# A change to a kernel

A Trainium2 kernel in raw Bass. Each change is traced through the code before it is run; then its result is given, and at the end why.

## The inputs

From the reference program:

~~~python
kernel_name = 'mk_cond_resid_d1_seqx_r2_6b83ad'
~~~

The reference program's inputs, by name, type and shape:

~~~text
x: float32 [16, 512, 512]
itok_BxS_0_999: int32 [16, 512]
itok_BxS_0_4: int32 [16, 512]
cond_512: float32 [16, 256]
cond_64: float32 [16, 64]
fside_Bx32_0: float32 [16, 32]
mask_BxS_ik0: int32 [16, 512]
L0_cond_pw_g: float32 [500, 512]
L0_cond_pw_b: float32 [500, 512]
L0_cond_cp_g: float32 [5, 512]
L0_cond_cp_b: float32 [5, 512]
L0_cond_tm_g: float32 [5, 512]
L0_cond_tm_b: float32 [5, 512]
L0_cond_ms_g: float32 [3, 512]
L0_cond_ms_b: float32 [3, 512]
L0_cond_mem_W1: float32 [256, 512]
L0_cond_mem_b1: float32 [512]
L0_cond_mem_W2: float32 [512, 512]
L0_cond_mem_b2: float32 [512]
L0_cond_mem_g: float32 [512]
L0_cond_mem_be: float32 [512]
L0_cond_noi_W1: float32 [64, 512]
L0_cond_noi_b1: float32 [512]
L0_cond_noi_W2: float32 [512, 512]
L0_cond_noi_b2: float32 [512]
L0_cond_noi_g: float32 [512]
L0_cond_noi_be: float32 [512]
L0_cond_res_W1: float32 [32, 512]
L0_cond_res_b1: float32 [512]
L0_cond_res_W2: float32 [512, 512]
L0_cond_res_b2: float32 [512]
L0_cond_res_g: float32 [512]
L0_cond_res_be: float32 [512]
L0_cond_int_W1: float32 [3072, 512]
L0_cond_int_b1: float32 [512]
L0_cond_int_W2: float32 [512, 512]
L0_cond_int_b2: float32 [512]
L0_cond_int_g: float32 [512]
L0_cond_int_be: float32 [512]
L0_cond_aw: float32 [6]
~~~

## The kernel

This version passes the check below. Parts that the changes do not touch are left out, as marked.

~~~python
from contextlib import ExitStack
import numpy as np
import concourse.bass as bass
from concourse import mybir
from concourse.alu_op_type import AluOpType as ALU
BATCHES, TOKENS, D = 16, 512, 512
P = 128
TT = TOKENS // P
FT = D // P
KT = 4 * FT
PAIRS = KT // 2
SLOTS = 4
STAGE = 6
EPS = 1e-5
NETS = 3
NR = NETS * 32
ORDER = [("x", f) for f in range(FT)]
for _f in range(FT):
    ORDER += [("t", _f), ("s", _f)]
# ... lines 20 to 25 stand in the diff
    ACT = mybir.ActivationFunctionType
# ... lines 27 to 30 left out
    with ExitStack() as ctx:
        def sb(name, shape, dt=f32):
            return ctx.enter_context(nc.sbuf_tensor(name, shape, dt))
        def sem(name):
            return ctx.enter_context(nc.semaphore(name))
# ... lines 36 to 38 left out
        xc = sb("xc", [P, FT, TOKENS])
        stats_bc = sb("stats_bc", [P, P, 2, TT])
        r_sb = sb("r_sb", [P, TT, D])
        cat_hi = sb("cat_hi", [P, SLOTS, 2, TOKENS], f32r)
        with ExitStack() as before:
            v_ring = before.enter_context(nc.sbuf_tensor("v_ring", [P, SLOTS, 2, TOKENS], f32))
        cat_lo = sb("cat_lo", [P, SLOTS, 2, TOKENS], f32r)
        with ExitStack() as prologue:
            def scratch(name, shape, dt=f32):
                return prologue.enter_context(nc.sbuf_tensor(name, shape, dt))
# ... lines 49 to 57 left out
        w1_hi = sb("w1_hi", [P, KT, D], f32r)
        with ExitStack() as before:
            w1_raw = before.enter_context(nc.sbuf_tensor("w1_raw", [P, KT, D], f32))
        w1_lo = sb("w1_lo", [P, KT, D], f32r)
        with ExitStack() as before:
            keep = before.enter_context(nc.sbuf_tensor("keep", [P, NETS * FT, D], f32))
# ... lines 64 to 67 left out
        class_tab = sb("class_tab", [P, 2, D], f32r)
        with ExitStack() as before:
            net_b2 = before.enter_context(nc.sbuf_tensor("net_b2", [NR, D], f32))
        class_bias = sb("class_bias", [P, D], f32r)
        onehot = sb("onehot", [P, TOKENS], f32r)
        scaled = sb("scaled", [P, TOKENS], f32r)
        ids_sb = sb("ids_sb", [P, TOKENS], i32)
# ... lines 75 to 77 left out
        row_ids = sb("row_ids", [P, BATCHES * 2 * TT], i32)
# ... lines 79 to 84 left out
        xmv = sb("xmv", [P, TT, 2])
        xve = sb("xve", [P, TT])
        xrs = sb("xrs", [P, TT])
        x_pack = sb("x_pack", [P, 2, 2, TT])
        split = sb("split", [P, 2, TT])
# ... lines 90 to 98 left out
        net_g = sb("net_g", [NR, D])
        nst = sb("nst", [P, 6])
        nmv = sb("nmv", [P, 2])
        nrs = sb("nrs", [P, 2])
        def part(name, *dims):
            at, n = small_at[name]
            v = small_sb[:, at:at + n]
# ... lines 106 to 112 stand in the diff
        hid_ps = ctx.enter_context(nc.psum_tensor("hid_ps", [P, FT, D], f32))
        made_ps = ctx.enter_context(nc.psum_tensor("made_ps", [P, 2, TOKENS], f32))
        o_ps = ctx.enter_context(nc.psum_tensor("o_ps", [P, 2, D], f32))
        last_ps = [made_ps[:, 0, :], made_ps[:, 1, :], o_ps[:, 0, :], o_ps[:, 1, :]]
        mean_on, dev_on = v_ring[:, 3, 1, :], [cat_lo[:, 2, i, :] for i in range(2)]
        sel_all, sel_dev = v_ring[:, 3, 0, 2 * P:3 * P], [cat_lo[:, 3, 0, i * P:(i + 1) * P] for i in range(2)]
        dev_ps, mean_ps = o_ps[:, 0, :], o_ps[:, 1, :]
        small_in = sem("small_in")
        rows_bc_in = sem("rows_bc_in")
        row_ids_in = sem("row_ids_in")
        net_rows_in = sem("net_rows_in")
# ... lines 124 to 129 stand in the diff
        dve_used = sem("dve_used")
# ... lines 131 to 136 left out
        dve_chain = sem("dve_chain")
        sum_begun = sem("sum_begun")
        sum_done = sem("sum_done")
        sum_hi_done = sem("sum_hi_done")
        sum_lo_done = sem("sum_lo_done")
        tab_hi_done = sem("tab_hi_done")
# ... lines 143 to 149 stand in the diff
        net_rs = sem("net_rs")
        m_rows = sem("m_rows")
        net_turned = sem("net_turned")
        mT_ready = sem("mT_ready")
        batch_summed = sem("batch_summed")
        batch_rows = sem("batch_rows")
        batch_turned = sem("batch_turned")
# ... lines 157 to 162 stand in the diff
        stored = [sem(f"stored{t}") for t in range(TT)]
# ... lines 164 to 169 left out
        xrs_done = sem("xrs_done")
# ... lines 171 to 179 stand in the diff
        yrs_done = sem("yrs_done")
# ... lines 181 to 183 left out
        xaggr = sem("xaggr")
        x_lo_done = sem("x_lo_done")
        centred = sem("centred")
        onehot_ready = sem("onehot_ready")
        scaled_ready = sem("scaled_ready")
# ... lines 189 to 202 left out
        x_hi_done = sem("x_hi_done")
# ... lines 204 to 209 left out
        used = sem("used")
# ... lines 211 to 222 left out
        tiles = []
        def add(tensor, row, rows=P):
# ... lines 225 to 227 left out
        NET = [add(W1s[0], c * P) for c in range(2)] + [add(W1s[n], 0, W1s[n].shape[0]) for n in (1, 2)]
        NETW2 = [add(W2s[n], k * P) for k in range(FT) for n in range(NETS)]
        W2 = [add(int_W2, k * P) for k in range(FT)]
        PE_TILES = NET + NETW2
# ... lines 232 to 234 left out
        def count(order, n):
            return order.index(n) + 1
# ... lines 237 to 245 left out
        def slot(n):
            return n % SLOTS
        block = ctx.enter_context(nc.Block())
        @block.sync
        def _(sp):
            def load_x(b):
                wait(sp, ymul, TT * b)
                sp.dma_start(x_sb[:, :, :], x_v[b]).then_inc(x_in, 16)
            def load_ids(b):
                wait(sp, onehot_ready, b)
                wait(sp, scaled_ready, b)
                sp.dma_start(ids_sb[:, :], ids[b]).then_inc(ids_in, 16)
# ... lines 258 to 265 stand in the diff
                wait(sp, centred, FT * b)
                wait(sp, scaled_ready, b)
                for v in range(2):
                    sp.dma_start(stats_bc[64 * v:64 * v + 64, :, :, :].rearrange("q p s t -> q (p s t)"),
# ... lines 270 to 274 left out
            def stage_load(n):
                src, rows_in_tile = tiles[n]
                if n >= STAGE:
                    released(sp, n - STAGE)
                sp.dma_start(stage[n % STAGE][0:rows_in_tile, :], src).then_inc(stage_in[n % STAGE], 16)
            def mod_load(i):
                kind, f = ORDER[i]
# ... lines 282 to 304 stand in the diff
            stage_load(NETW2[1])
            for i, v in enumerate((net_b2[:, :], net_g[:, :], net_be)):
                sp.dma_start(v, net_vecs[:, i, :]).then_inc(net_rows_in, 16)
# ... lines 308 to 344 left out
        def _(pool):
            def rstd(stat_sem, stat_count, ve, ve_sem, rs, rs_sem, mv, cols, nth):
                pool.wait_ge(stat_sem, stat_count)
                pool.tensor_tensor(ve[:, cols], mv[:, cols, 1], eps_col[:, cols], ALU.add).then_inc(ve_sem, 1)
                pool.wait_ge(ve_sem, nth)
# ... lines 350 to 371 stand in the diff
                    wait(pool, rows_in[t], 16 * b)
                pool.nop(nofuse=True)
                pool.tensor_copy(path_now[:, :], row_ids[:, bass.ds(b * 2 * TT, TT)]).then_inc(path_ready, 1)
# ... lines 375 to 399 left out
            def add_x(b, t):
# ... lines 401 to 415 stand in the diff
            pool.memset(eps_col[:, :], EPS).then_inc(half_ready, 1)
            pool.memset(split_by[:, :], 4097.0).then_inc(half_ready, 1)
            pool.memset(net_hidT[:, :, :], 0.0).then_inc(cols_cleared, 1)
            pool.memset(mT[:, :, :], 0.0).then_inc(cols_cleared, 1)
# ... lines 420 to 439 stand in the diff
            for t in range(TT):
# ... lines 441 to 443 left out
            for t in range(TT):
                y_rstd(0, t)
            def chunk(b, first=False, last=False):
                if first:
                    x_rstd(b + 1)
                    net_rstd()
                if not last:
                    path_ids(b + 1)
                    gather(b + 1, 0)
                    gather(b + 1, 1)
# ... lines 454 to 494 left out
            pool.tensor_tensor(scaled[32:33, :], b2_bc[32:33, :], scaled[32:33, :].bitcast(f32),
                               ALU.subtract).then_inc(b2_ready, 1)
            pool.wait_ge(b2_ready, 1)
            for t in range(TT):
                out_rstd(BATCHES - 1, t)
# ... lines 500 to 506 stand in the diff
                act.activation(w1_hi[:, k, :], w1_raw[:, k, :], ACT.Copy).then_inc(sum_hi_done, 1)
            def w_high(i):
                j = SOURCE[ORDER[i][0]]
                act.wait_ge(mod_in[i - FT], 16)
                act.activation(w1_hi[:, i, :], w1_raw[:, i, :], ACT.Copy, scale=w_mix[:, j:j + 1]).then_inc(act_used, 1)
            def w2_high(k):
                if k == 0:
# ... lines 514 to 527 stand in the diff
                act.wait_ge(v_done, FT * b + j + 1)
                act.activation(cat_hi[:, slot(TS0 + j), :, :], v_ring[:, slot(TS0 + j), :, :], ACT.Copy).then_inc(ts_hi_done, 1)
            def h_high(b, i):
                act.wait_ge(filled, 6 * b + FT + i + 1)
                act.wait_ge(used, 6 * b + 3 + i)
                act.activation(cat_hi[:, slot(H0 + i), :, :], made_ps[:, :, :], ACT.Copy).then_inc(h_hi_done, 1)
# ... lines 534 to 537 left out
            def hidden(b, h):
                act.wait_ge(hid_done, FT * b + h + 1)
                wait(act, second_done, TT * b)
                act.activation(z_sb[:, h, :], hid_ps[:, h, :], ACT.Silu,
                               bias=batch_bias[:, h, bass.ds(b, 1)]).then_inc(z_done, 1)
# ... lines 543 to 587 stand in the diff
                for h in range(FT):
# ... lines 589 to 620 left out
        def _(dve):
            def link(ins):
                links[0] += 1
                ins.then_inc(dve_chain, 1)
                dve.wait_ge(dve_chain, links[0])
            def x_stats(b, t):
                if t == 0:
                    dve.wait_ge(x_in, 16 * (b + 1))
                dve.bn_stats(xst[:, t, :], x_sb[:, t, :]).then_inc(xstat, 1)
                dve.wait_ge(xstat, TT * b + t + 1)
                dve.nop(nofuse=True)
                dve.bn_aggr(xmv[:, t, :], xst[:, t, :]).then_inc(xaggr, 1)
# ... lines 633 to 639 left out
            def centre(b):
                dve.wait_ge(x_lo_done, 2 * (b + 1))
                stats_here(b)
                mean = stats_bc[:, :, 0, :].rearrange("q p t -> q t p").unsqueeze(1).to_broadcast([P, FT, TT, P])
                v = xc[:, :, :].rearrange("q f (t p) -> q f t p", t=TT)
                dve.tensor_tensor(v, v, mean, ALU.subtract).then_inc(centred, FT)
            def centre_tile(f):
# ... lines 647 to 652 stand in the diff
                    dve.wait_ge(biased, FT - 1)
                    dve.wait_ge(hid_done, 1)
# ... lines 655 to 665 stand in the diff
                                         ids_sb[:, :].rearrange("q (t p) -> q t p", t=TT), cls_val[:, 0:1],
                                         stats_bc[:, :, 1, :].rearrange("q p t -> q t p"),
                                         ALU.is_equal, ALU.mult).then_inc(scaled_ready, 1)
            def ts_mult(b, j):
                dve.wait_ge(filled, 6 * b + j + 1)
                if j == 0 or (isinstance(b, int) and b == 0):
                    dve.wait_ge(centred, FT * b + (j + 1 if isinstance(b, int) and b == 0 else FT))
                if j < 2:
                    wait(dve, hid_done, FT * b)
                else:
                    dve.wait_ge(used, 6 * b + j - 1)
                dve.tensor_tensor(v_ring[:, slot(TS0 + j), :, :], made_ps[:, :, :],
                                  xc[:, j:j + 1, :].to_broadcast([P, 2, TOKENS]), ALU.mult).then_inc(v_done, 1)
            def ts_low(b, j):
                dve.wait_ge(ts_hi_done, FT * b + j + 1)
                dve.tensor_tensor(cat_lo[:, slot(TS0 + j), :, :], v_ring[:, slot(TS0 + j), :, :],
                                  cat_hi[:, slot(TS0 + j), :, :].bitcast(f32), ALU.subtract).then_inc(ts_lo_done, 1)
            def h_low(b, i):
                dve.wait_ge(h_hi_done, 2 * b + i + 1)
                dve.tensor_tensor(cat_lo[:, slot(H0 + i), :, :], made_ps[:, :, :],
                                  cat_hi[:, slot(H0 + i), :, :].bitcast(f32), ALU.subtract).then_inc(h_lo_done, 1)
# ... lines 687 to 692 left out
            def y_add(b, t):
                n = TT * b + t + 1
                dve.wait_ge(ymul, n)
                dve.scalar_tensor_tensor(y_sb[:, t, :], y_sb[:, t, :], xrs[:, t:t + 1], pw_rows[:, t, D:2 * D],
                                         ALU.mult, ALU.add).then_inc(yadd, 1)
                dve.wait_ge(yadd, n)
                dve.bn_stats(yst[:, t, :], y_sb[:, t, :]).then_inc(ystat, 1)
                dve.wait_ge(ystat, n)
                dve.nop(nofuse=True)
                dve.bn_aggr(ymv[:, t, :], yst[:, t, :]).then_inc(yaggr, 1)
            def y_norm(b, t):
                n = TT * b + t + 1
                dve.wait_ge(yaggr, n)
                dve.wait_ge(class_rows_in[t], 16 * (b + 1))
                dve.scalar_tensor_tensor(y_sb[:, t, :], y_sb[:, t, :], ymv[:, t, 0:1], pw_rows[:, t, 0:D],
                                         ALU.subtract, ALU.mult).then_inc(yscaled, 1)
# ... lines 709 to 751 left out
            def out_sum(b, t):
# ... lines 753 to 756 left out
                dve.scalar_tensor_tensor(r_sb[:, t, :], o_sb[:, t % 2, :], frs[:, t:t + 1], be_bc,
                                         ALU.mult, ALU.add).then_inc(out_ready, 1)
# ... lines 759 to 783 stand in the diff
                    dve.wait_ge(sum_done, 2 * k + j)
            def w_low(i):
                n, j = MOD[i - FT], SOURCE[ORDER[i][0]]
                dve.wait_ge(act_used, count(ACT_TILES, n))
                dve.scalar_tensor_tensor(w1_lo[:, i, :], w1_raw[:, i, :], w_mix[:, j:j + 1],
                                         w1_hi[:, i, :].bitcast(f32), ALU.mult, ALU.subtract).then_inc(dve_used, 1)
            def w2_low(k):
                n = W2[k]
                dve.wait_ge(act_used, count(ACT_TILES, n))
                dve.tensor_tensor(w2_lo[:, k, :], stage[n % STAGE], w2_hi[:, k, :].bitcast(f32),
                                  ALU.subtract).then_inc(dve_used, 1)
            def class_columns():
# ... lines 796 to 800 left out
                for cols, at, shift in groups:
                    for base in (HI, AGAIN):
                        dve.tensor_copy(cols[:, :, base + at:base + at + 5], shift).then_inc(cols_ready, 1)
                dve.wait_ge(cols_ready, 6)
                for cols, at, shift in groups:
                    dve.tensor_tensor(cols[:, :, LO + at:LO + at + 5], shift,
# ... lines 807 to 814 stand in the diff
            def nets_stats():
                dve.wait_ge(pe_used, count(PE_TILES, NETW2[-1]))
                dve.wait_ge(net_rows_in, 16 * 3)
                link(dve.tensor_tensor(net_h[:, :], o_ps[0:NR, 0, :], net_b2[:, :], ALU.add))
                link(dve.bn_stats(nst[0:NR, :], net_h[:, :]))
# ... lines 820 to 829 stand in the diff
                for n in range(NETS):
# ... lines 831 to 839 stand in the diff
                    dve.tensor_scalar(batch_bias[:, h, :], o_ps[:, 0, h * BATCHES:(h + 1) * BATCHES],
                                      ib1_cols[:, h:h + 1], None, ALU.add).then_inc(batch_bias_ready, 1)
            links = [0]
            dve.wait_ge(small_in, 16)
# ... lines 844 to 846 left out
            link(dve.reduce_sum(w_tmp[:, 2:3], w_mix, AX.X))
            link(dve.reciprocal(w_tmp[:, 3:4], w_tmp[:, 2:3]))
            dve.tensor_scalar(w_mix, w_mix, w_tmp[:, 3:4], None, ALU.mult).then_inc(mix_ready, 1)
# ... lines 850 to 877 stand in the diff
                y_mul(0, 0)
                y_mul(0, 1)
                ts_mult(0, 2)
                y_mul(0, 2)
                y_mul(0, 3)
                ts_low(0, 2)
# ... lines 884 to 926 stand in the diff
                y_add(b, 2)
                ts_low(b, 1)
                y_add(b, 3)
                y_norm(b, 2)
# ... lines 931 to 977 left out
# ... lines 978 to 995 stand in the diff
                pe.wait_ge(dve_used, count(DVE_TILES, MOD[i]))
                pe.matmul(o_ps[:, 1, :], class_cols[:, i, :], w1_hi[:, FT + i, :], start=(i == 0), stop=False)
                ins = pe.matmul(o_ps[:, 1, :], class_cols[:, i, :], w1_lo[:, FT + i, :], start=False, stop=(i == MODS - 1))
# ... lines 999 to 1029 left out
            def fill(b, j):
                if j == 0:
                    wait(pe, h_lo_done, 2 * b)
                    pe.wait_ge(scaled_ready, b + 1)
                    if isinstance(b, int) and b == 0:
                        pe.wait_ge(tables_ready, 1)
                else:
                    pe.wait_ge(v_done, FT * b + j)
                for i in range(2):
                    ins = pe.matmul(made_ps[:, i, :], class_tab[:, i, j * P:(j + 1) * P], scaled[:, :],
                                    start=True, stop=True)
                ins.then_inc(filled, 1)
# ... lines 1042 to 1052 left out
            def first_part(k, h, start=False, stop=False):
                hi, lo = cat_hi[:, slot(k // 2), k % 2, :], cat_lo[:, slot(k // 2), k % 2, :]
                cols = slice(h * P, (h + 1) * P)
                acc = hid_ps[:, h, :]
                pe.matmul(acc, w1_hi[:, k, cols], hi, start=start, stop=False)
                pe.matmul(acc, w1_hi[:, k, cols], lo, start=False, stop=False)
                return pe.matmul(acc, w1_lo[:, k, cols], hi, start=False, stop=stop)
# ... lines 1060 to 1066 left out
            def pair(b, n):
                pair_ready(b, n)
                for k in (2 * n, 2 * n + 1):
                    if isinstance(b, int) and b == 0:
                        pe.wait_ge(dve_used, count(DVE_TILES, MOD[k - FT]))
                    for h in range(FT):
                        ins = first_part(k, h)
                ins.then_inc(used, 1)
            def first_pair(b):
                pair_ready(b, 0)
                pe.wait_ge(onehot_ready, b + 1)
                for h in range(FT):
                    pe.wait_ge(z_done, FT * (b - 1) + h + 1)
                    bias(h, start=True)
# ... lines 1081 to 1103 stand in the diff
                for h in range(FT):
                    ins = first_part(2 * n + half, h)
                if half:
                    ins.then_inc(used, 1)
# ... lines 1108 to 1123 left out
            def second(b, t):
# ... lines 1125 to 1131 left out
                for k in range(FT):
                    pe.matmul(acc, hid_hi[:, k, cols], w2_hi[:, k, :], start=(k == 0), stop=False)
                    pe.matmul(acc, hid_lo[:, k, cols], w2_hi[:, k, :], start=False, stop=False)
                    ins = pe.matmul(acc, hid_hi[:, k, cols], w2_lo[:, k, :], start=False, stop=(k == FT - 1))
                ins.then_inc(second_done, 1)
            def last_second(t):
# ... lines 1138 to 1143 left out
                for k in range(FT):
# ... lines 1145 to 1148 left out
# ... lines 1149 to 1160 stand in the diff
                    nets_output(i)
                fill(0, 3)
# ... lines 1163 to 1180 left out
            def chunk(b, last=False):
# ... lines 1182 to 1203 left out
                    last_pairs(b, h)
# ... lines 1205 to 1211 stand in the diff
                chunk(i + 2)
            chunk(BATCHES - 1, last=True)
_NETS = ["mem", "noi", "res"]
def kernel(**inputs):
# ... lines 1216 to 1229 left out
    def cols(v):
        return v.reshape(FT, P).T
    def turned(tab):
        t = tab.T.reshape(FT, P, -1).transpose(1, 0, 2)
# ... lines 1234 to 1241 stand in the diff
            n = len(cond(name))
            class_of[at:at + n, 0] = np.arange(n)
    fold = np.zeros((P, BATCHES), np.float32)
    net_vecs = np.zeros((NETS, 32, 3, D), np.float32)
# ... lines 1246 to 1248 left out
    pieces = dict(
# ... lines 1250 to 1254 left out
        sT=np.concatenate([features_first(given(n)) for n in ("cond_512", "cond_64", "fside_Bx32_0")], axis=1),
        shifts=np.concatenate([turned(cond(n)) for n in ("tm_b", "ms_b", "cp_b")], axis=1),
        fold=fold,
    )
    small_at, at = {}, 0
# ... lines 1260 to 1267 left out
        xT=put("xT", xs.reshape(BATCHES, P, TT, FT, P).transpose(0, 4, 3, 2, 1).reshape(BATCHES, P, FT * TOKENS)),
        ids=put("ids", np.where((np.arange(P) % 32 < SCL)[:, None], by_column(cls), by_column(scl))),
        pid=put("pid", np.stack([pathway.reshape(BATCHES, P, TT), cls.reshape(BATCHES, P, TT)], axis=2)
                .transpose(1, 0, 2, 3).reshape(P, BATCHES * 2 * TT)),
        cp=put("cp", cond("cp_g")),
        small=put("small", np.concatenate(list(pieces.values()), axis=1)), small_at=small_at,
        tm_g=put("tm_g", cond("tm_g")), ms_g=put("ms_g", cond("ms_g")),
# ... lines 1275 to 1279 left out
        int_W1=put("int_W1", cond("int_W1")), int_W2=put("int_W2", cond("int_W2")),
# ... lines 1281 to 1285 left out
~~~

## The check

Each version is built for the chip and then run in the instruction-level simulator with its race detector on. The run must end, and the outputs must be finite and agree with the reference within bounds. A version can fail by a data race, a semaphore race, a deadlock, NaN or inf, wrong values, a read of memory that it has not written, or a refusal by the build. The simulator fills memory that was never written with NaN and refuses most reads of bytes that still belong to an earlier tile.

## Change 1, to the kernel above

~~~diff
--- before.py
+++ after.py
@@ -20,6 +20,7 @@
 ORDER += [("h", f) for f in range(FT)]
 MODS = KT - FT
 TS0, H0 = 2, 6
+WARM = (18, 4)
 HI, LO, AGAIN, SCL = 0, 32, 64, 16
 def build(nc, x, xT, ids, pid, small, small_at, tm_g, ms_g, rows, net_vecs, pw, cp, W1s, W2s, int_W1, int_W2, out):
     f32, f32r, i32 = mybir.dt.float32, mybir.dt.float32r, mybir.dt.int32
@@ -106,7 +107,7 @@
             return v.rearrange("p (a b) -> p a b", b=dims[0]) if dims else v
         w_mix, ident, cls_val = part("aw"), part("identity"), part("class_of")
         b1_cols, ib1_cols = part("b1T"), part("ib1T")
-        sT, shifts, fold = part("sT", BATCHES), part("shifts", 5), part("fold")
+        sT, shifts, fold = part("sT", 32), part("shifts", 5), part("fold")
         stage = [r_sb[:, 0, :], r_sb[:, 1, :], stage_more[:, 0, :], stage_more[:, 1, :], r_sb[:, 2, :], r_sb[:, 3, :]]
         tab_raw = y_sb[:, 2:4, :]
         net_be = rows_bc[0:NR, 2, :]
@@ -124,6 +125,7 @@
         table_in = sem("table_in")
         tab_cleared = sem("tab_cleared")
         sum_in = [sem(f"sum_in{k}") for k in range(FT)]
+        sum_more_in = [sem(f"sum_more_in{k}") for k in range(FT)]
         stage_in = [sem(f"stage_in{i}") for i in range(STAGE)]
         mod_in = [sem(f"mod_in{k}") for k in range(FT, KT)]
         pe_used = sem("pe_used")
@@ -143,7 +145,10 @@
         tables_ready = sem("tables_ready")
         cols_ready = sem("cols_ready")
         class_summed = sem("class_summed")
+        class_bias_hi = sem("class_bias_hi")
         class_bias_ready = sem("class_bias_ready")
+        net_hid_rows = sem("net_hid_rows")
+        net_hid_turned = sem("net_hid_turned")
         net_silu = sem("net_silu")
         net_stats = sem("net_stats")
         net_ve = sem("net_ve")
@@ -157,6 +162,7 @@
         batch_bias_ready = sem("batch_bias_ready")
         x_in = sem("x_in")
         xT_in = sem("xT_in")
+        xT_half_in = sem("xT_half_in")
         ids_in = sem("ids_in")
         stats_out = sem("stats_out")
         stats_in = [sem(f"stats_in{i}") for i in range(2)]
@@ -171,9 +177,9 @@
         xsplit = sem("xsplit")
         x_packed = sem("x_packed")
         sel_ready = sem("sel_ready")
-        first_split = sem("first_split")
         mean_diag = sem("mean_diag")
         dev_diag = sem("dev_diag")
+        rest_diag = sem("rest_diag")
         mean_spread = sem("mean_spread")
         dev_spread = sem("dev_spread")
         yve_done = sem("yve_done")
@@ -258,8 +264,16 @@
             def load_xT(b):
                 wait(sp, v_done, FT * b)
                 sp.dma_start(xc[:, :, :].rearrange("q f j -> q (f j)"), xT[b]).then_inc(xT_in, 16)
+            def load_xT_half(i):
+                sp.dma_start(xc[:, 2 * i:2 * i + 2, :].rearrange("q f j -> q (f j)"),
+                             xT[0][:, 2 * i * TOKENS:(2 * i + 2) * TOKENS]).then_inc((xT_half_in, xT_in)[i], 16)
+            def keep_load(k):
+                for j in range(NETS):
+                    row = (2 + j) * D + k * P
+                    sp.dma_start(keep[:, NETS * k + j, :], int_W1[row:row + P, :]
+                                 ).then_inc((sum_in if j == 0 else sum_more_in)[k], 16)
             def spread_stats(b):
-                sp.wait_ge(x_packed, 4 * b)
+                sp.wait_ge(x_packed, 4 * b + 2)
                 sp.dma_start(stats_dram.rearrange("v p m -> p v m"),
                              x_pack[:, :, :, :].rearrange("p v s t -> p v (s t)")).then_inc(stats_out, 16)
                 sp.wait_ge(stats_out, 16 * b)
@@ -282,23 +296,21 @@
                 row = SOURCE[kind] * D + f * P
                 sp.dma_start(w1_raw[:, i, :], int_W1[row:row + P, :]).then_inc(mod_in[i - FT], 16)
             sp.dma_start(small_sb[:, :], small).then_inc(small_in, 16)
+            load_xT_half(0)
+            keep_load(0)
             load_x(0)
-            load_xT(0)
-            sp.wait_ge(tab_cleared, 1)
-            for base in (HI, LO, AGAIN):
-                sp.dma_start(tab_raw[base:base + 5, 0, :], tm_g).then_inc(table_in, 16)
-                sp.dma_start(tab_raw[base + SCL:base + SCL + 3, 1, :], ms_g).then_inc(table_in, 16)
-            for k in range(FT):
-                for j in range(NETS):
-                    row = (2 + j) * D + k * P
-                    sp.dma_start(keep[:, NETS * k + j, :], int_W1[row:row + P, :]).then_inc(sum_in[k], 16)
-                if k == 1:
-                    load_ids(0)
-                    sp.dma_start(row_ids[:, :], pid).then_inc(row_ids_in, 16)
-            for i in range(FT, FT + 6):
-                mod_load(i)
+            keep_load(1)
+            load_xT_half(1)
+            load_ids(0)
+            keep_load(2)
+            keep_load(3)
+            mod_load(FT)
+            mod_load(FT + 1)
             for n in NET:
                 stage_load(n)
+            for i in range(FT + 2, FT + 6):
+                mod_load(i)
+            sp.dma_start(row_ids[:, :], pid).then_inc(row_ids_in, 16)
             for i in range(FT + 6, KT):
                 mod_load(i)
             stage_load(NETW2[0])
@@ -350,22 +362,22 @@
                 pool.tensor_tensor(rs[:, cols], ve[:, cols], minus_half[:, cols], ALU.pow).then_inc(rs_sem, 1)
             def x_rstd(b):
                 if isinstance(b, int) and b == 1:
-                    pool.wait_ge(dev_diag, 2)
+                    pool.wait_ge(dev_diag, 1)
+                    pool.wait_ge(rest_diag, 1)
                 else:
                     wait(pool, stats_out, 16 * (b - 1))
                 rstd(xaggr, TT * (b + 1), xve, xve_done, xrs, xrs_done, xmv, slice(0, TT), b + 1)
-                if isinstance(b, int) and b == 0:
-                    return
                 pool.nop(nofuse=True)
-                pool.tensor_copy(x_pack[:, 0, 0, :], xmv[:, :, 0]).then_inc(x_packed, 1)
-                pool.tensor_copy(x_pack[:, 1, 0, :], xmv[:, :, 0]).then_inc(x_packed, 1)
+                if not (isinstance(b, int) and b == 0):
+                    pool.tensor_copy(x_pack[:, 0, 0, :], xmv[:, :, 0]).then_inc(x_packed, 1)
+                    pool.tensor_copy(x_pack[:, 1, 0, :], xmv[:, :, 0]).then_inc(x_packed, 1)
                 pool.wait_ge(xrs_done, b + 1)
                 pool.tensor_tensor(split[:, 0, :], xrs[:, :], split_by[:, :], ALU.mult).then_inc(xsplit, 1)
-                pool.wait_ge(xsplit, 2 * b - 1)
+                pool.wait_ge(xsplit, 2 * b + 1)
                 pool.tensor_tensor(split[:, 1, :], split[:, 0, :], xrs[:, :], ALU.subtract).then_inc(xsplit, 1)
-                pool.wait_ge(xsplit, 2 * b)
+                pool.wait_ge(xsplit, 2 * b + 2)
                 pool.tensor_tensor(x_pack[:, 0, 1, :], split[:, 0, :], split[:, 1, :], ALU.subtract).then_inc(x_packed, 1)
-                pool.wait_ge(x_packed, 4 * b - 1)
+                pool.wait_ge(x_packed, 4 * b + 1)
                 pool.tensor_tensor(x_pack[:, 1, 1, :], xrs[:, :], x_pack[:, 0, 1, :], ALU.subtract).then_inc(x_packed, 1)
             def path_ids(b):
                 for t in range(TT):
@@ -401,15 +413,12 @@
                 pool.wait_ge(out_ready, TT * b + t + 1)
                 pool.nop(nofuse=True)
                 pool.dma_start(r_sb[:, t, :], x_v[b][:, t, :], accum_op=ALU.add).then_inc(added[t], 16)
-            def sum_low(k):
-                pool.wait_ge(sum_hi_done, k + 1)
-                pool.tensor_tensor(w1_lo[:, k, :], w1_raw[:, k, :], w1_hi[:, k, :].bitcast(f32),
-                                   ALU.subtract).then_inc(sum_lo_done, 1)
             def net_rstd():
                 pool.wait_ge(net_stats, 1)
                 pool.tensor_tensor(nrs[0:NR, 0:1], nmv[0:NR, 1:2], eps_col[0:NR, 0:1], ALU.add).then_inc(net_ve, 1)
                 pool.wait_ge(net_ve, 1)
                 pool.tensor_tensor(nrs[0:NR, 1:2], nrs[0:NR, 0:1], minus_half[0:NR, 0:1], ALU.pow).then_inc(net_rs, 1)
+            pool.memset(sel_all, 1.0).then_inc(sel_ready, 1)
             pool.memset(tab_raw, 0.0).then_inc(tab_cleared, 1)
             pool.memset(class_cols[:, :, :].bitcast(f32), 0.0).then_inc(cols_cleared, 1)
             pool.memset(minus_half[:, :], -0.5).then_inc(half_ready, 1)
@@ -420,20 +429,10 @@
             pool.memset(cat_lo[:, 3, 0, 0:P // 2].bitcast(f32), 1.0).then_inc(sel_ready, 1)
             pool.memset(cat_lo[:, 3, 0, P // 2:P + P // 2].bitcast(f32), 0.0).then_inc(sel_ready, 1)
             pool.memset(cat_lo[:, 3, 0, P + P // 2:2 * P].bitcast(f32), 1.0).then_inc(sel_ready, 1)
-            pool.memset(sel_all, 1.0).then_inc(sel_ready, 1)
             pool.wait_ge(cols_cleared, 3)
             pool.wait_ge(half_ready, 3)
             pool.wait_ge(sel_ready, 4)
             x_rstd(0)
-            pool.wait_ge(xrs_done, 1)
-            sum_low(0)
-            pool.wait_ge(sum_lo_done, 1)
-            pool.wait_ge(tab_hi_done, 1)
-            pool.tensor_tensor(class_tab[LO:LO + 32, :, :], tab_raw[LO:LO + 32, :, :],
-                               class_tab[LO:LO + 32, :, :].bitcast(f32), ALU.subtract).then_inc(tables_ready, 1)
-            pool.wait_ge(tables_ready, 1)
-            for k in range(1, FT):
-                sum_low(k)
             pool.wait_ge(row_ids_in, 16)
             path_ids(0)
             class_ids(0)
@@ -500,7 +499,7 @@
         @block.scalar
         def _(act):
             def sum_first(k):
-                act.wait_ge(sum_in[k], 16 * NETS)
+                act.wait_ge(sum_in[k], 16)
                 act.activation(w1_raw[:, k, :], keep[:, NETS * k, :], ACT.Copy, scale=w_mix[:, 2:3]).then_inc(sum_begun, 1)
             def sum_high(k):
                 act.wait_ge(sum_done, 2 * (k + 1))
@@ -514,14 +513,34 @@
                     act.wait_ge(batch_rows, 1)
                 stage_wait(act, W2[k])
                 act.activation(w2_hi[:, k, :], stage[W2[k] % STAGE], ACT.Copy).then_inc(act_used, 1)
+            def nets_rows():
+                act.wait_ge(pe_used, count(PE_TILES, NET[-1]))
+                act.activation(net_h[:, :], o_ps[0:NR, 0, :], ACT.Copy).then_inc(net_hid_rows, 1)
             def nets_silu():
-                act.wait_ge(pe_used, count(PE_TILES, NET[-1]))
+                act.wait_ge(net_hid_turned, 1)
                 act.wait_ge(cols_cleared, 2)
                 for i in range(NETS * FT):
-                    act.activation(net_hidT[:, i, 0:BATCHES], o_ps[:, 0, i * BATCHES:(i + 1) * BATCHES],
+                    at = i % FT * NR + i // FT * 32
+                    act.activation(net_hidT[:, i, 0:BATCHES], o_ps[:, 0, at:at + BATCHES],
                                    ACT.Silu, bias=b1_cols[:, i:i + 1]).then_inc(net_silu, 1)
+            def mean_diagonal():
+                act.wait_ge(xaggr, TT)
+                for t in range(TT):
+                    act.activation(mean_on[:, t * P:(t + 1) * P], ident, ACT.Copy,
+                                   scale=xmv[:, t, 0:1]).then_inc(mean_diag, 1)
+            def rest_diagonal():
+                act.wait_ge(x_packed, 2)
+                for t in range(TT):
+                    ins = act.activation(dev_on[1][:, t * P:(t + 1) * P], ident, ACT.Copy, scale=x_pack[:, 1, 1, t:t + 1])
+                ins.then_inc(rest_diag, 1)
+            def class_high():
+                act.wait_ge(class_summed, 1)
+                act.activation(class_bias[:, :], o_ps[:, 1, :], ACT.Copy).then_inc(class_bias_hi, 1)
+            def batch_copy():
+                act.wait_ge(batch_summed, 1)
+                act.activation(net_h[:, :], o_ps[0:NR, 1, :], ACT.Copy).then_inc(batch_rows, 1)
             def x_high(b, i):
-                act.wait_ge(xT_in, 16 * (b + 1))
+                act.wait_ge(xT_half_in if isinstance(b, int) and b == 0 and i == 0 else xT_in, 16 * (b + 1))
                 wait(act, used, 6 * (b - 1) + 5 + i)
                 act.activation(cat_hi[:, slot(i), :, :], xc[:, 2 * i:2 * i + 2, :], ACT.Copy).then_inc(x_hi_done, 1)
             def ts_high(b, j):
@@ -543,45 +562,54 @@
             def hidden_high(b, i):
                 act.wait_ge(z_done, FT * b + 2 * i + 2)
                 act.activation(hid_hi[:, 2 * i:2 * i + 2, :], z_sb[:, 2 * i:2 * i + 2, :], ACT.Copy).then_inc(hid_hi_done, 1)
+            act.wait_ge(tab_cleared, 1)
+            for base in (HI, LO, AGAIN):
+                act.dma_start(tab_raw[base:base + 5, 0, :], tm_g).then_inc(table_in, 16)
+                act.dma_start(tab_raw[base + SCL:base + SCL + 3, 1, :], ms_g).then_inc(table_in, 16)
             act.wait_ge(mix_max, 1)
             act.activation(w_mix, w_mix, ACT.Exp, bias=w_tmp[:, 0:1]).then_inc(mix_exp, 1)
+            x_high(0, 0)
             act.wait_ge(mix_ready, 1)
-            x_high(0, 0)
             sum_first(0)
-            x_high(0, 1)
             act.wait_ge(table_in, 16 * 6)
             act.activation(class_tab[:, :, :], tab_raw, ACT.Copy).then_inc(tab_hi_done, 1)
             sum_high(0)
             sum_first(1)
+            x_high(0, 1)
+            sum_high(1)
             sum_first(2)
-            sum_high(1)
+            mean_diagonal()
+            sum_high(2)
             sum_first(3)
-            sum_high(2)
+            rest_diagonal()
             sum_high(3)
             def first_chunk():
                 w_high(4)
                 w_high(5)
+                ts_high(0, 0)
+                nets_rows()
                 w_high(6)
                 w_high(7)
-                ts_high(0, 0)
+                ts_high(0, 1)
+                nets_silu()
                 w_high(8)
                 w_high(9)
-                nets_silu()
-                ts_high(0, 1)
                 w_high(10)
                 w_high(11)
+                ts_high(0, 2)
                 w_high(12)
                 w_high(13)
-                ts_high(0, 2)
                 w_high(14)
                 w_high(15)
                 ts_high(0, 3)
                 for t in range(TT):
                     y_hat(0, t)
+                h_high(0, 0)
+                class_high()
+                h_high(0, 1)
                 x_high(1, 0)
-                h_high(0, 0)
                 x_high(1, 1)
-                h_high(0, 1)
+                batch_copy()
                 for k in range(FT):
                     w2_high(k)
                 act.wait_ge(batch_bias_ready, FT)
@@ -647,6 +675,14 @@
                 dve.wait_ge(x_lo_done, f // 2 + 1)
                 dve.wait_ge(mean_spread, 1)
                 dve.tensor_tensor(xc[:, f, :], xc[:, f, :], mean_ps, ALU.subtract).then_inc(centred, 1)
+            def onehot_first():
+                dve.wait_ge(ids_in, 16)
+                dve.tensor_scalar(onehot[:, :], ids_sb[:, :], cls_val[:, 0:1], None, ALU.is_equal).then_inc(onehot_ready, 1)
+            def scaled_first():
+                dve.wait_ge(ids_in, 16)
+                dve.wait_ge(dev_spread, 1)
+                dve.scalar_tensor_tensor(scaled[:, :], ids_sb[:, :], cls_val[:, 0:1], dev_ps,
+                                         ALU.is_equal, ALU.mult).then_inc(scaled_ready, 1)
             def onehots(b):
                 dve.wait_ge(ids_in, 16 * (b + 1))
                 if isinstance(b, int) and b == 1:
@@ -655,11 +691,6 @@
                 else:
                     wait(dve, used, 6 * (b - 1) + 1)
                 dve.tensor_scalar(onehot[:, :], ids_sb[:, :], cls_val[:, 0:1], None, ALU.is_equal).then_inc(onehot_ready, 1)
-                if isinstance(b, int) and b == 0:
-                    dve.wait_ge(dev_spread, 1)
-                    dve.scalar_tensor_tensor(scaled[:, :], ids_sb[:, :], cls_val[:, 0:1], dev_ps,
-                                             ALU.is_equal, ALU.mult).then_inc(scaled_ready, 1)
-                    return
                 stats_here(b)
                 wait(dve, filled, 6 * (b - 1) + FT)
                 dve.scalar_tensor_tensor(scaled[:, :].rearrange("q (t p) -> q t p", t=TT),
@@ -759,25 +790,21 @@
             def diagonal(out, stat):
                 return dve.tensor_tensor(out.rearrange("q (t p) -> q t p", t=TT), ident.unsqueeze(1).to_broadcast([P, TT, P]),
                                          stat.unsqueeze(2).to_broadcast([P, TT, P]), ALU.mult)
-            def x_means():
-                dve.wait_ge(xaggr, TT)
+            def dev_diagonal():
+                dve.wait_ge(x_packed, 1)
                 dve.nop(nofuse=True)
-                diagonal(mean_on, xmv[:, :, 0]).then_inc(mean_diag, 1)
-            def x_deviations():
-                dve.wait_ge(xrs_done, 1)
-                dve.tensor_scalar(split[:, 0, :], xrs[:, :], 4097.0, None, ALU.mult).then_inc(first_split, 1)
-                dve.wait_ge(first_split, 1)
-                dve.tensor_tensor(split[:, 1, :], split[:, 0, :], xrs[:, :], ALU.subtract).then_inc(first_split, 1)
-                dve.wait_ge(first_split, 2)
-                dve.tensor_tensor(x_pack[:, 0, 1, :], split[:, 0, :], split[:, 1, :], ALU.subtract).then_inc(first_split, 1)
-                dve.wait_ge(first_split, 3)
-                dve.tensor_tensor(x_pack[:, 1, 1, :], xrs[:, :], x_pack[:, 0, 1, :], ALU.subtract).then_inc(first_split, 1)
-                dve.wait_ge(first_split, 4)
-                dve.nop(nofuse=True)
-                for i in range(2):
-                    diagonal(dev_on[i], x_pack[:, i, 1, :]).then_inc(dev_diag, 1)
+                diagonal(dev_on[0], x_pack[:, 0, 1, :]).then_inc(dev_diag, 1)
+            def tab_low():
+                dve.wait_ge(tab_hi_done, 1)
+                dve.tensor_tensor(class_tab[LO:LO + 32, :, :], tab_raw[LO:LO + 32, :, :],
+                                  class_tab[LO:LO + 32, :, :].bitcast(f32), ALU.subtract).then_inc(tables_ready, 1)
+            def sum_low(k):
+                dve.wait_ge(sum_hi_done, k + 1)
+                dve.tensor_tensor(w1_lo[:, k, :], w1_raw[:, k, :], w1_hi[:, k, :].bitcast(f32),
+                                  ALU.subtract).then_inc(sum_lo_done, 1)
             def sum_blocks(k):
                 dve.wait_ge(sum_begun, k + 1)
+                dve.wait_ge(sum_more_in[k], 16 * (NETS - 1))
                 for j in (1, 2):
                     dve.scalar_tensor_tensor(w1_raw[:, k, :], keep[:, NETS * k + j, :], w_mix[:, 2 + j:3 + j], w1_raw[:, k, :],
                                              ALU.mult, ALU.add).then_inc(sum_done, 1)
@@ -807,8 +834,7 @@
                                       cols[:, :, HI + at:HI + at + 5].bitcast(f32),
                                       ALU.subtract).then_inc(cols_ready, 1)
             def class_rows():
-                dve.wait_ge(class_summed, 1)
-                link(dve.tensor_copy(class_bias[:, :], o_ps[:, 1, :]))
+                dve.wait_ge(class_bias_hi, 1)
                 dve.tensor_tensor(class_bias[AGAIN:AGAIN + 32, :], o_ps[AGAIN:AGAIN + 32, 1, :],
                                   class_bias[AGAIN:AGAIN + 32, :].bitcast(f32),
                                   ALU.subtract).then_inc(class_bias_ready, 1)
@@ -820,10 +846,10 @@
                 dve.bn_aggr(nmv[0:NR, :], nst[0:NR, :]).then_inc(net_stats, 1)
             def nets_norm():
                 dve.wait_ge(net_rs, 1)
-                link(dve.tensor_scalar(net_h[:, :], net_h[:, :], nmv[0:NR, 0:1], nrs[0:NR, 1:2],
-                                       ALU.subtract, ALU.mult))
-                link(dve.tensor_tensor(net_h[:, :], net_h[:, :], net_g[:, :], ALU.mult))
-                dve.tensor_tensor(net_h[:, :], net_h[:, :], net_be, ALU.add).then_inc(m_rows, 1)
+                link(dve.scalar_tensor_tensor(net_h[:, :], net_h[:, :], nmv[0:NR, 0:1], net_g[:, :],
+                                              ALU.subtract, ALU.mult))
+                dve.scalar_tensor_tensor(net_h[:, :], net_h[:, :], nrs[0:NR, 1:2], net_be,
+                                         ALU.mult, ALU.add).then_inc(m_rows, 1)
             def nets_weigh():
                 dve.wait_ge(net_turned, 1)
                 turned = o_ps[:, 0, 0:FT * NR].rearrange("p (k q) -> p k q", q=NR)
@@ -831,9 +857,6 @@
                     cols = slice(32 * n, 32 * n + BATCHES)
                     dve.tensor_scalar(mT[:, :, cols], turned[:, :, cols], w_mix[:, 2 + n:3 + n], None,
                                       ALU.mult).then_inc(mT_ready, 1)
-            def batch_copy():
-                dve.wait_ge(batch_summed, 1)
-                dve.tensor_copy(net_h[:, :], o_ps[0:NR, 1, :]).then_inc(batch_rows, 1)
             def add_b1():
                 dve.wait_ge(batch_turned, 1)
                 for h in range(FT):
@@ -850,28 +873,36 @@
             dve.wait_ge(mix_ready, 1)
             def first_chunk():
                 class_columns()
-                for t in range(TT):
-                    x_stats(0, t)
                 x_low(0, 0)
-                x_means()
                 sum_blocks(0)
-                x_deviations()
+                x_stats(0, 0)
+                sum_low(0)
+                x_stats(0, 1)
+                x_stats(0, 2)
+                x_stats(0, 3)
+                sum_blocks(1)
+                tab_low()
+                sum_low(1)
                 x_low(0, 1)
-                for k in range(1, FT):
-                    sum_blocks(k)
-                onehots(0)
+                sum_blocks(2)
+                dev_diagonal()
+                sum_low(2)
+                sum_blocks(3)
+                scaled_first()
+                sum_low(3)
                 centre_tile(0)
                 w_low(4)
                 w_low(5)
                 ts_mult(0, 0)
+                onehot_first()
                 centre_tile(1)
+                ts_low(0, 0)
+                ts_mult(0, 1)
                 w_low(6)
-                ts_low(0, 0)
                 w_low(7)
-                ts_mult(0, 1)
                 centre_tile(2)
+                ts_low(0, 1)
                 centre_tile(3)
-                ts_low(0, 1)
                 w_low(8)
                 w_low(9)
                 dve.wait_ge(tables_ready, 1)
@@ -884,43 +915,45 @@
                 w_low(10)
                 w_low(11)
                 y_add(0, 0)
+                y_add(0, 1)
                 ts_mult(0, 3)
-                y_add(0, 1)
-                ts_low(0, 3)
                 y_add(0, 2)
                 y_add(0, 3)
+                ts_low(0, 3)
+                w_low(12)
+                for t in range(TT):
+                    y_norm(0, t)
+                w_low(13)
+                w_low(14)
+                w_low(15)
+                nets_stats()
+                h_low(0, 0)
+                class_rows()
+                nets_norm()
+                h_low(0, 1)
                 for t in range(TT):
                     x_stats(1, t)
-                for t in range(TT):
-                    y_norm(0, t)
-                for i in range(12, KT):
-                    w_low(i)
-                nets_stats()
                 x_low(1, 0)
-                h_low(0, 0)
-                nets_norm()
-                h_low(0, 1)
-                class_rows()
+                nets_weigh()
                 x_low(1, 1)
-                nets_weigh()
-                centre(1)
                 y_mul(1, 0)
                 y_mul(1, 1)
-                batch_copy()
+                centre(1)
                 add_b1()
                 onehots(1)
-                for k in range(FT):
-                    w2_low(k)
-                y_add(1, 0)
-                y_add(1, 1)
-                y_norm(1, 0)
-                y_norm(1, 1)
-                dve.wait_ge(rows_bc_in, 16)
             def chunk(b, last=False):
                 ts_mult(b, 0)
                 hidden_low(b - 1, 0)
                 ts_low(b, 0)
                 hidden_low(b - 1, 1)
+                if isinstance(b, int) and b == 1:
+                    for k in range(FT):
+                        w2_low(k)
+                    y_add(b, 0)
+                    y_add(b, 1)
+                    y_norm(b, 0)
+                    y_norm(b, 1)
+                    dve.wait_ge(rows_bc_in, 16)
                 y_mul(b, 2)
                 y_mul(b, 3)
                 ts_mult(b, 1)
@@ -978,18 +1011,17 @@
             last_sum(TT - 1)
         @block.tensor
         def _(pe):
-            def nets_hidden(n):
-                parts = (0, 1) if n == 0 else (n + 1,)
-                for c in parts:
+            def nets_hidden():
+                for c in range(NETS + 1):
+                    n, depth = max(c - 1, 0), tiles[NET[c]][1]
                     stage_wait(pe, NET[c])
-                for h in range(FT):
-                    i = n * FT + h
-                    for c in parts:
-                        depth = tiles[NET[c]][1]
-                        ins = pe.matmul(o_ps[:, 0, i * BATCHES:(i + 1) * BATCHES],
-                                        stage[NET[c] % STAGE][0:depth, h * P:(h + 1) * P], sT[0:depth, c, :],
-                                        start=(c == parts[0]), stop=(c == parts[-1]))
-                ins.then_inc(pe_used, len(parts))
+                    pe.matmul(o_ps[32 * n:32 * n + 32, 0, :], sT[0:depth, c, :], stage[NET[c] % STAGE][0:depth, :],
+                              start=(c != 1), stop=(c != 0)).then_inc(pe_used, 1)
+            def nets_hidden_turn():
+                pe.wait_ge(net_hid_rows, 1)
+                for k in range(FT):
+                    ins = pe.transpose(o_ps[:, 0, k * NR:(k + 1) * NR], net_h[:, k * P:(k + 1) * P], ident[0:NR, 0:NR])
+                ins.then_inc(net_hid_turned, 1)
             def class_sum(i):
                 if i == 0:
                     pe.wait_ge(cols_ready, 9)
@@ -1081,23 +1113,34 @@
                     first_part(0, h)
                     ins = first_part(1, h)
                 ins.then_inc(used, 1)
-            def spread_first():
+            def warm(n):
+                for i in range(n):
+                    pe.matmul(mean_ps[:, 0:P], sel_all, sel_all, start=True, stop=True)
+            def mean_first():
+                pe.wait_ge(mean_diag, TT)
+                pe.matmul(mean_ps, sel_all, mean_on, start=True, stop=True).then_inc(mean_spread, 1)
+            def dev_first():
                 pe.wait_ge(sel_ready, 4)
-                pe.wait_ge(mean_diag, 1)
-                pe.matmul(mean_ps, sel_all, mean_on, start=True, stop=True).then_inc(mean_spread, 1)
-                pe.wait_ge(dev_diag, 2)
+                pe.wait_ge(dev_diag, 1)
                 pe.matmul(dev_ps, sel_dev[0], dev_on[0], start=True, stop=False)
+                pe.wait_ge(rest_diag, 1)
                 pe.matmul(dev_ps, sel_dev[1], dev_on[1], start=False, stop=True).then_inc(dev_spread, 1)
-            def x_pairs():
-                for k in range(FT):
-                    pe.wait_ge(sum_lo_done, k + 1)
-                    pe.wait_ge(x_lo_done, k // 2 + 1)
-                    for h in range(FT):
-                        ins = first_part(k, h, start=(k == 0))
-                    if k % 2:
-                        ins.then_inc(used, 1)
-                    if k == 2:
-                        fill(0, 0)
+            def x_high_part(k):
+                hi, lo = cat_hi[:, slot(k // 2), k % 2, :], cat_lo[:, slot(k // 2), k % 2, :]
+                pe.wait_ge(sum_hi_done, k + 1)
+                pe.wait_ge(x_hi_done, k // 2 + 1)
+                for h in range(FT):
+                    pe.matmul(hid_ps[:, h, :], w1_hi[:, k, h * P:(h + 1) * P], hi, start=(k == 0), stop=False)
+                pe.wait_ge(x_lo_done, k // 2 + 1)
+                for h in range(FT):
+                    pe.matmul(hid_ps[:, h, :], w1_hi[:, k, h * P:(h + 1) * P], lo, start=False, stop=False)
+            def x_low_part(k):
+                hi = cat_hi[:, slot(k // 2), k % 2, :]
+                pe.wait_ge(sum_lo_done, k + 1)
+                for h in range(FT):
+                    ins = pe.matmul(hid_ps[:, h, :], w1_lo[:, k, h * P:(h + 1) * P], hi, start=False, stop=False)
+                if k % 2:
+                    ins.then_inc(used, 1)
             def half_pair(b, n, half):
                 if half == 0:
                     pair_ready(b, n)
@@ -1149,12 +1192,24 @@
                     ins = pe.matmul(last_ps[t], hid_hi[:, k, cols], w2_lo[:, k, :], start=False, stop=(k == FT - 1))
                 ins.then_inc(second_done, 1)
             def first_chunk():
-                spread_first()
-                x_pairs()
-                for n in range(NETS):
-                    nets_hidden(n)
+                pe.wait_ge(sel_ready, 1)
+                warm(WARM[0])
+                x_high_part(0)
+                x_low_part(0)
+                warm(WARM[1])
+                x_high_part(1)
+                x_low_part(1)
+                mean_first()
+                x_high_part(2)
+                x_low_part(2)
+                dev_first()
+                x_high_part(3)
+                fill(0, 0)
+                x_low_part(3)
+                nets_hidden()
                 fill(0, 1)
                 pair(0, 2)
+                nets_hidden_turn()
                 fill(0, 2)
                 pair(0, 3)
                 for i in range(6):
@@ -1205,7 +1260,6 @@
                 if last:
                     for t in range(TT):
                         last_second(t)
-            pe.wait_ge(small_in, 16)
             first_chunk()
             chunk(1)
             with pe.Fori(0, BATCHES - 3) as i:
@@ -1234,8 +1288,8 @@
         return np.pad(t, ((0, 0), (0, 0), (0, 5 - t.shape[2]))).reshape(P, -1)
     def features_first(v):
         t = v.T
-        t = np.pad(t, ((0, -len(t) % P), (0, 0)))
-        return t.reshape(-1, P, BATCHES).transpose(1, 0, 2).reshape(P, -1)
+        t = np.pad(t, ((0, -len(t) % P), (0, 32 - BATCHES)))
+        return t.reshape(-1, P, 32).transpose(1, 0, 2).reshape(P, -1)
     class_of = np.full((P, 1), -1.0, np.float32)
     for base in (HI, LO, AGAIN):
         for name, at in (("tm_g", base), ("ms_g", base + SCL)):
~~~

### Trace

1. The diff in order.
 - `WARM`; `sT` padded to 32 columns; semaphores `sum_more_in`, `class_bias_hi`, `net_hid_rows`, `net_hid_turned`, `xT_half_in`, `rest_diag` added; `first_split` gone.
 - SP: `xT[0]` in two halves, `keep` loads split over two semaphores, prologue reordered, table loads moved to ACT; `spread_stats` waits `4 * b + 2`.
 - Pool: `x_rstd(0)` now builds the split in `x_pack`; `sum_low` and the table's low part leave; `sel_all` memset first.
 - ACT: gains `nets_rows`, `mean_diagonal`, `rest_diagonal`, `class_high`, `batch_copy`; reordered.
 - DVE: gains `dev_diagonal`, `tab_low`, `sum_low`, `onehot_first`, `scaled_first`; fused `nets_norm`; `first_chunk` reordered, `w2_low` moved to chunk 1.
 - PE: nets hidden as rows in `o_ps[:, 0, :]` plus transposes; warm matmuls in `o_ps[:, 1, :]`; x pairs split in high and low parts; `small_in` wait removed.
 - Host: `features_first` pads to 32.

2. Counters of `x_rstd`. At b=0, `xsplit` goes 1, 2 against waits of 1 and 2; `x_packed` goes 1, 2 against a wait of 1. At b=1 two copies take `x_packed` to 4, the high part to 5 (wait `4*1+1`), the low part to 6, and `spread_stats(1)` waits 6. `xsplit` goes 3, 4. At b=2 the waits are 9 and 10. Consistent.

3. Input halves. `load_xT_half(0)` raises `xT_half_in` to 16 and half 1 raises `xT_in` to 16; `x_high(0, 0)` waits the former, `x_high(0, 1)` the latter, and batch 1 waits 32. `keep` j=0 gives `sum_in[k]` 16; j=1,2 give `sum_more_in[k]` 32, and the wait is `16 * (NETS - 1)` = 32. Each waits the full count.

4. Does PE read `sT` or `ident` unloaded, with `small_in` removed? `warm` reads only `sel_all`, behind `sel_ready` 1, whose first increment is now the `sel_all` memset. `x_high_part(0)` waits `sum_hi_done`, which follows ACT's wait for `mix_ready`, which follows DVE's `small_in` wait. Closed transitively before `nets_hidden`.

5. Nets hidden accumulation. c=0: n=0, start True, stop False; c=1: n=0, start False, stop True; c=2 and 3: n=1, 2, start and stop True. Outputs are partitions 0:32, 32:64, 64:96 of bank 0. The Trainium skill's PSUM page clears bits per bank and quadrant, so the groups are independent. Host width is 32 and `part("sT", 32)` agrees. ACT reads `at = i % FT * 96 + i // FT * 32`; i=0 gives 0, i=5 gives 128, i=11 gives 352, matching transposes at `k * NR`.

6. Bank 0 reuse: `dev_ps` is read by `scaled_first`, and `fill(0, 0)` waits `scaled_ready` 1 before `nets_hidden`. Bank 1: `ts_low(0, 1)` now precedes `centre_tile(3)`, so does a class sum overwrite `mean_ps` too early? The printed stretch after `pair(0, 3)` is six `nets_output` calls, then `fill(0, 3)`, which waits `v_done` 3, after `centre_tile(3)`. No class sum stands before it, so this closes.

7. Ring scratch: `mean_on`, `sel_all` and `dev_on` lie in slots 2 and 3. `ts_mult(0, 0)` waits `filled` 1, issued by PE after `dev_first` and gated by `dev_spread`. Closed.

8. `class_bias` shares its address with `net_b2`, released just before it. Formerly DVE both read `net_b2` and wrote `class_bias`. Now ACT writes after `class_summed` 1, while `nets_stats` on DVE reads `net_b2` after `w_low(15)`. Whether PE's last class sum follows anything after `nets_stats` stands in lines left out; a race is possible but not shown.

9. DVE reorder at the end of `first_chunk`. New order: `nets_stats()`, `h_low(0, 0)`, `class_rows()`, `nets_norm()`, `h_low(0, 1)`, then `x_stats(1, t)` for four t. Formerly `x_stats(1, t)` stood before `nets_stats`. What does `nets_norm` wait for? `dve.wait_ge(net_rs, 1)`. That increment is the second operation of Pool's `net_rstd`.

10. Where does Pool issue it? The unchanged code in `chunk` reads `if first:` `x_rstd(b + 1)` then `net_rstd()`. The first chunk is batch 0, so `x_rstd(1)` comes ahead of it. Inside, `dev_diag` 1 and `rest_diag` 1 are met, then `rstd(xaggr, TT * (b + 1), ...)` executes `pool.wait_ge(stat_sem, stat_count)` with 4 * 2 = 8.

11. Who raises `xaggr` to 8? Only `dve.bn_aggr(xmv...).then_inc(xaggr, 1)` in `x_stats`. Batch 0's calls give 4: `x_stats(0, 0)` to `x_stats(0, 3)`. The next four are `x_stats(1, t)`, now after `nets_norm()`. Each sequencer reads its stream in order and holds at its wait. Thus DVE holds at `net_rs >= 1` with `xaggr` = 4, and Pool holds at `xaggr >= 8` before `net_rstd`. Neither can move.

12. Could another path open the cycle? `net_rs` is incremented in `net_rstd` alone among printed lines, and its printed call is the one behind `x_rstd(1)`. ACT and PE raise neither semaphore. The change reorders DVE only; its Pool hunks leave the `chunk` order as it was. The cycle holds on every schedule.

13. Remaining places: `batch_copy` on ACT feeds its own `batch_rows` wait in `w2_high(0)`, and `w2_low` in chunk 1 follows; neither blocks earlier. The `net_b2` question of step 8 is at most possible. The cycle between `nets_norm` and `x_rstd(1)` is certain, so the run is expected to stop there with batch 0 incomplete.

Verdict before the run: it deadlocks (chance of passing: 4 in 100).

### Result

The version failed with a data race.

~~~text
RaceCondition: Single-core race (core 0)
WRITE(class_bias) without proper synchronization with prior op READ(net_b2) which is DVE instruction #85, but this WRITE is only synchronized with DVE instructions through #84.
Prior Instruction I-1339 : DVE TensorTensor wait:S[net_rows_in]>=48 out=[dt.float32@net_h_set:[[512, 96], [1, 512]]] in=[dt.float32@o_ps_set:[[1024, 96], [1, 512]], dt.float32@net_b2_set:[[512, 96], [1, 512]]] op=AluOpType.add  update:S[dve_chain]++1
Current Instruction I-902 : ACT Activation wait:S[class_summed]>=1 out=[dt.float32r@class_bias_set:[[512, 128], [1, 512]]] in=[dt.float32@o_ps_set+512:[[1024, 128], [1, 512]], 0, 1, 0] func=ActivationFunctionType.Copy  update:S[class_bias_hi]++1
~~~

## Trying a fix

Step 8 names this fault: ACT I-902 writes `class_bias` over the `net_b2` that DVE #85, I-1339, reads, synchronized only through #84. `class_high` must also wait for `net_stats`. Steps 9 to 12 show a second fault: `x_stats(1, t)` must precede `nets_norm`.

~~~diff
--- before.py
+++ after.py
@@ -535,4 +535,5 @@
                 ins.then_inc(rest_diag, 1)
             def class_high():
+                act.wait_ge(net_stats, 1)
                 act.wait_ge(class_summed, 1)
                 act.activation(class_bias[:, :], o_ps[:, 1, :], ACT.Copy).then_inc(class_bias_hi, 1)
@@ -927,4 +928,6 @@
                 w_low(14)
                 w_low(15)
+                for t in range(TT):
+                    x_stats(1, t)
                 nets_stats()
                 h_low(0, 0)
@@ -932,6 +935,4 @@
                 nets_norm()
                 h_low(0, 1)
-                for t in range(TT):
-                    x_stats(1, t)
                 x_low(1, 0)
                 nets_weigh()
~~~

`net_stats` rises only after the linked read of `net_b2`, and DVE reaches it before its wait for `class_bias_hi`, so the new wait closes no printed cycle. With `x_stats(1, t)` first, `xaggr` reaches 8 and Pool passes `x_rstd(1)` to `net_rstd`. The move restores their former order. The many other reorderings, over scratch memory and bank 1, may still hide a race; that is the main risk. Chance of passing: 72 in 100.

The patched version passed the check.

The run confirms that the two changes together pass in the simulator; the patched version was not run on a chip. The wait cures the race. Neither change was run alone, so the hang is not shown by a run. The move takes back a line of the reordering: `x_stats(1, t)` again precedes `nets_stats()`. Calling `net_rstd()` before `x_rstd(b + 1)` in Pool's `chunk` is another place to break the cycle, likely keeping that part.

## Why change 1 failed

The message gives the deciding rule: a compute engine's write needs synchronisation with another engine's earlier read of the same bytes. Before the change DVE wrote `class_bias` itself, in `class_rows()` after `nets_stats()`, whose `link` waits for the add. The Trainium skill's architecture page also calls unsynchronised concurrent access a real hazard. On a chip ACT could overwrite `net_b2` during or before the add and spoil `net_h`; whether the timing strikes is not run.

The trace in hindsight. Step 8 named the right pair, then stopped at "a race is possible but not shown". It did not take the printed gate, `pe.wait_ge(dve_used, count(DVE_TILES, MOD[i]))`, which reaches only to `w_low(15)`. The list `DVE_TILES` and the calls of `class_sum` stand in lines left out, but the message's #84, directly before the add at #85, agrees with this. It also did not use the order of `class_rows()` before `nets_norm()`. A class sum that waited for `m_rows` would hang, so that later wait could not protect the add.

Step 13 ranked the hang first as certain. `class_rows()` waits for `class_bias_hi`, which the racing ACT write raises, and only then does DVE reach `nets_norm()`. The cycle of steps 9 to 12 can therefore be met only after that write. The cycle follows from the printed waits, with Pool's left-out call for batch 0 taken to set `first`, though its hang was not run. The patched version does not have it, as it calls `x_stats(1, t)` before `nets_stats()`.

Step 12's "The change reorders DVE only" is false, since ACT and PE are reordered too.

To carry over. When a write to a buffer that reuses another's bytes moves to a different engine, check that its waits reach past the old buffer's last read, which program order and `link` waits had covered before. When a hang is also found, check whether the racing write must run before the hang can be reached.
